# A change to a kernel

A Trainium2 kernel in raw Bass. Each change is traced through the code before it is run; then its result is given, and at the end why.

## The inputs

From the reference program:

~~~python
kernel_name = 'mk_gnn_resnorm_d2_gnn_r32_81ebd7'
~~~

The reference program's inputs, by name, type and shape:

~~~text
x: float32 [3125, 256]
src: int32 [53125]
dst: int32 [53125]
edge_attr_64: float32 [53125, 64]
edge_weight: float32 [53125]
L0_gnn_W1: float32 [256, 256]
L0_gnn_b1: float32 [256]
L0_gnn_W2: float32 [256, 256]
L0_gnn_b2: float32 [256]
L1_gnn_eps: float32 []
L1_gnn_ee_w1: float32 [64, 256]
L1_gnn_ee_b1: float32 [256]
L1_gnn_ee_w2: float32 [256, 256]
L1_gnn_ee_b2: float32 [256]
L1_gnn_w1: float32 [256, 1024]
L1_gnn_b1: float32 [1024]
L1_gnn_g1: float32 [1024]
L1_gnn_be1: float32 [1024]
L1_gnn_w2: float32 [1024, 1024]
L1_gnn_b2: float32 [1024]
L1_gnn_g2: float32 [1024]
L1_gnn_be2: float32 [1024]
L1_gnn_w3: float32 [1024, 256]
L1_gnn_b3: float32 [256]
L1_gnn_bn_g: float32 [256]
L1_gnn_bn_b: float32 [256]
~~~

## The kernel

This version passes the check below. Parts that the changes do not touch are left out, as marked.

~~~python
from contextlib import ExitStack
import concourse.bass as bass
from concourse import mybir
F32 = mybir.dt.float32
F32R = mybir.dt.float32r
I32 = mybir.dt.int32
ALU = mybir.AluOpType
ACT = mybir.ActivationFunctionType
AX_X = mybir.AxisListType.X
N, E, D, ED, H = 3125, 53125, 256, 64, 1024
P = 128
BLOCKS = -(-N // P)
# ... lines 13 to 34 left out
KD = D // 128
KH = H // 128
# ... lines 37 to 43 left out
def wait(eng, sem, value):
    if isinstance(value, int) and value <= 0:
        return
    eng.wait_ge(sem, value)
# ... lines 48 to 154 left out
    first = 1 if isinstance(b, int) and b == 0 else 0
# ... lines 156 to 172 left out
    first = 1 if isinstance(p, int) and p == 1 else 0
# ... lines 174 to 181 left out
def gnn_program(nc, x, xT, src, dst, weight, attrT, w1T, w2T, bias01, bias02, eps_in, ee_w1, ee_b1row, ee_b1,
# ... lines 183 to 187 left out
    with ExitStack() as keep:
# ... lines 189 to 375 left out
        with ExitStack() as cb:
            def s2(name, shape, dt):
                return sb(name, shape, dt, cb)
            def m2(name):
                return sem(name)
            def place(address):
                assert nc.sbuf_base <= address
                if nc.sbuf_base < address:
                    s2(f"unused{address}", [P, (address - nc.sbuf_base) // 4], F32)
                assert nc.sbuf_base == address
            assert nc.sbuf_base == weights_base
            w1_low = s2("w1_low", [128, KD, H], F32R)
            w2_low = s2("w2_low", [128, KH, H], F32R)
            w3_low = s2("w3_low", [128, KH, D], F32R)
            w1_high = s2("w1_high", [128, KD, H], F32R)
            a1 = s2("a1", [128, 2, KH, P], F32R)
            zero2 = s2("zero2", [P, P], F32)
            place(raw_base + 8 * 4 * D)
            bias_12 = s2("bias_12", [P, H + D], F32)
            bng, bnb = s2("bng", [P, D], F32), s2("bnb", [P, D], F32)
            h = s2("h", [P, D], F32)
            ident_r = s2("ident_r", [P, P], F32R)
            place(msg_base)
            w2_high = s2("w2_high", [128, KH, H], F32R)
            place(msg_base + 8 * 16 * D)
            grow = s2("grow", [P, TILES, 2 * D], F32R)
            hT = s2("hT", [128, 2, KD * P], F32R)
            place(spare_base)
            bias_0 = s2("bias_0", [P, H], F32)
            g1, be1 = s2("g1", [128, KH], F32), s2("be1", [128, KH], F32)
            g2, be2 = s2("g2", [128, KH], F32), s2("be2", [128, KH], F32)
            idx2 = [s2(f"idx2_{c}", [P, m], I32) for c, (_, m) in enumerate(CHUNKS)]
            bs = [s2(f"bs{n}", [P, 2, 6], F32) for n in range(2)]
            mv = [s2(f"mv{n}", [P, 8], F32) for n in range(2)]
            fs = s2("fs", [P, 6], F32)
            fm = s2("fm", [P, 8], F32)
            place(counts_base)
            t = s2("t", [P, D], F32)
            v = s2("v", [P, D], F32)
            x1f = s2("x1f", [P, D], F32)
            w3_high = s2("w3_high", [128, KH, D], F32R)
            own_table = {BLOCKS - 1: w3_high[:, 1:3, :], BLOCKS - 2: w3_high[:, 3:5, :]}
            aF1 = s2("aF1", [128, KH, P], F32)
            a2 = s2("a2", [128, 2, KH, P], F32R)
            aF = [s2("aF0", [128, KH, P], F32), aF1]
            zn = s2("zn", [P, H], F32)
            hbx = s2("hbx", [P, D], F32)
            assert nc.sbuf_base <= stores_base
            ps_s = psum("ps_s", [P, 512], cb)
            ps_z = [psum(f"ps_z{n}", [P, 2, 512], cb) for n in range(2)]
            ps_tr = psum("ps_tr", [128, 2, 512], cb)
            ps_y = psum("ps_y", [P, 512], cb)
            consts2, norms_in = m2("consts2"), m2("norms_in")
# ... lines 429 to 434 stand in the diff
            y_based = m2("y_based")
            banks_written = m2("banks_written")
            rebased = m2("rebased")
            last_high = m2("last_high")
            split_high = [m2(f"split_high{n}") for n in range(2)]
            idx2_ready = [m2(f"idx2_ready{c}") for c in range(3)]
            got = [m2(f"got{j}") for j in range(TILES)]
            hb_in, x1_in, x1_last_in = m2("hb_in"), m2("x1_in"), m2("x1_last_in")
            oh2_ready = m2("oh2_ready")
            sum_done = m2("sum_done")
            h_half, h_ready = m2("h_half"), m2("h_ready")
            h_summed, window_open, carried = m2("h_summed"), m2("window_open"), m2("carried")
            window_lanes = m2("window_lanes")
            h_turned = m2("h_turned")
            hT_high, hT_ready = m2("hT_high"), m2("hT_ready")
            z_done = [m2(f"z_done{n}") for n in range(2)]
            ln = [m2(f"ln{n}") for n in range(2)]
            std = [m2(f"std{n}") for n in range(2)]
            zn_ready = [[m2(f"zn_ready{n}_{half}") for half in range(2)] for n in range(2)]
            turned2 = [m2(f"turned2_{n}") for n in range(2)]
            relu_out = [m2(f"relu_out{n}") for n in range(2)]
            a_ready = [m2(f"a_ready{n}") for n in range(2)]
            y_done = m2("y_done")
            fin = m2("fin")
            fstd = m2("fstd")
            out_stored = m2("out_stored")
            FIRST_Z, LATE_Z = 5, 6
            AHEAD_GROUPS = 3
            SPLIT_SUM = 3
            LATE = 1
            LATE_SUM = 6
            LAST_SUM = SUMS - 1
            LN = 5
            FIN = 11
            X1_READ = 7
            pieces = [(w1_raw[:, k, :], w1_high[:, k, :], w1_low[:, k, :]) for k in range(KD)]
            pieces += [(w2_raw[:, k, :], w2_high[:, k, :], w2_low[:, k, :]) for k in range(KH)]
            pieces += [tuple(w[:, k:k + KH // 2, :] for w in (w3_raw, w3_high, w3_low)) for k in (0, KH // 2)]
            N_SPLIT = len(pieces)
            LAYER_1, LAYER_2 = 2 * KD, 2 * (KD + KH)
            FIRST_HALVES = LAYER_1 + KH
            def half_of(m):
                return (m // 2, m % 2) if m < LAYER_1 else (KD + (m - LAYER_1) % KH, (m - LAYER_1) // KH)
            def flat(part, half):
                if len(part.shape) == 3:
                    part = part.rearrange("p a b -> p (a b)")
                return part[:, half * 512:(half + 1) * 512]
            LAST = BLOCKS - 1
            def half_bank(m):
                if m < 4:
                    return ps_z[m // 2][:, m % 2, :]
                if m < 8:
                    return (ps_y[:, :], ps_tr[:, 1, :], ps_z[1][:, 0, :], ps_z[1][:, 1, :])[m - 4]
                if m < FIRST_HALVES:
                    return (ps_y[:, :], ps_z[1][:, 1, :])[m % 2]
                return (ps_z[0][:, 0, :], ps_z[0][:, 1, :], ps_y[:, :], ps_tr[:, 1, :])[(m - FIRST_HALVES) % 4]
            def half_bank_free(m):
                if m < 6:
                    return 0
                if m < 8:
                    return m - 3
                if m < FIRST_HALVES:
                    return 5 if m == 8 else m - 1
                if m < FIRST_HALVES + 4:
                    return FIRST_HALVES - 1 if m == FIRST_HALVES + 2 else 0
                return m - 3
# ... lines 501 to 861 left out
        def _(pe):
# ... lines 863 to 908 left out
            def count(acc, first, end, n, chain):
# ... lines 910 to 913 left out
                for a in range(first, end):
# ... lines 915 to 1007 left out
                products(path, last, 0)
                products(path, last, 1)
                turn(last)
                for part in range(KD, 3 * KD):
                    products(path, last, part)
            def general_program():
                pe.wait_ge(bias0_ready, 2)
                pe.wait_ge(prep, 3)
                pe.matmul(ps_sum[0][:, 0:D], zero_oh[:, :], r0[:, :], start=True, stop=True,
                          skip_group_check=True).then_inc(summed, NP)
                def general_block(b):
                    wait(pe, s_ready, b)
                    pe.matmul(ps_sum[0][:, 0:D], zero_oh[:, :], r0[:, :], start=True, stop=False,
                              skip_group_check=True)
                    pe.matmul(ps_sum[0][:, D:2 * D], zero_oh[:, :], r0[:, :], start=False, stop=False,
                              skip_group_check=True)
                    with pe.Fori(0, BLOCKS) as n:
                        q = b * BLOCKS + n
                        for k, (j0, m) in enumerate(PAIRS):
                            edge_layer(q, k, NP)
                            pe.wait_ge(oh_ready, NP * q + k + 1)
                            pe.wait_ge(message, NP * (q + 1) + k + 1)
                            for j in range(j0, j0 + m):
                                mm = add_tile(0, j, j, False, False)
                            mm.then_inc(summed, 1)
                    turn(b)
                    for part in range(3 * KD):
                        products(None, b, part)
                general_block(0)
                with pe.Fori(1, BLOCKS) as b:
                    general_block(b)
            def second_stage():
                def add_absent(p):
                    pe.wait_ge(counts_copied, 4)
                    for n in range(ABSENT_BLOCKS):
                        b = BLOCKS - ABSENT_BLOCKS + n
                        after(pe, dd_of, b, TABLE_MADE)
                        row = table_at(b, b % 2)[:, :, :].rearrange("p a d -> p (a d)")
                        if p == 1:
                            mm = pe.matmul(ps_s[:, :], counts[p][:, n * P:(n + 1) * P], row, start=False, stop=False,
                                           skip_group_check=True)
                            continue
                        for half in range(2):
                            mm = pe.matmul(ps_s[:, 0:D], counts[p][:, n * P:(n + 1) * P],
                                           row[:, half * D:(half + 1) * D], start=False,
                                           stop=n == ABSENT_BLOCKS - 1 and half == 1, skip_group_check=True)
                    mm.then_inc(absent_added, 1)
                def copy_highs(first, end):
                    for m in range(first, end):
# ... lines 1057 to 1064 stand in the diff
                    pe.wait_ge(*made)
                    pe.wait_ge(prep2, 3)
                    for bank in [ps_z[layer][:, n, :] for layer in range(2) for n in range(2)] + [ps_y[:, :]]:
                        for half in range(2):
                            mm = pe.matmul(bank[:, half * D:(half + 1) * D], zero2[:, :], lane[:, 0:D], start=half == 0,
                                           stop=half == 1, skip_group_check=True)
                    mm.then_inc(banks_written, 1)
                def add_tile(j, slot, start, stop):
                    return pe.matmul(ps_s[:, :], oh[:, slot, :], grow[:, j, :], start=start, stop=stop,
                                     skip_group_check=True)
                def add_window_tile(j, slot):
                    for half in range(2):
                        mm = pe.matmul(ps_y[:, D:2 * D], oh[:, slot, :], grow[:, j, half * D:(half + 1) * D],
                                       start=False, stop=False, skip_group_check=True)
                    return mm
                def first_step(path, c):
                    _, j0, m = path.steps[c]
                    for j in range(j0, j0 + m):
                        pe.wait_ge(got[j], 16)
                        for half in range(2):
                            mm = pe.matmul(ps_s[:, 0:D], oh[:, path.slot[c] + j - j0, :],
                                           grow[:, j, half * D:(half + 1) * D],
                                           start=c == 1 and j == j0 and half == 0, stop=False, skip_group_check=True)
                    if c == 1:
                        mm.then_inc(sum_done, 2)
                    elif c > 1:
                        mm.then_inc(sum_done, 1)
                    else:
                        mm.then_inc(sum_done, SUMS - LAST_PAIRS)
                def near_step(path, p, c):
                    span, j0, m = path.steps[c]
                    first, last = path.first_and_last(p)
                    if c == first[0]:
                        wait(pe, h_ready, p)
                    pe.wait_ge(oh2_ready, path.one_hots(p, c))
                    for j in range(j0, j0 + m):
                        kind = path.tile_kind(p, c, j)
                        if kind is None:
                            continue
                        if kind == WINDOW and (c, j) == path.first_window(p):
                            pe.wait_ge(window_open, p - WINDOWS + 1)
                        pe.wait_ge(got[j], 16 * path.fills(p + span, j))
                        if kind == LANES:
                            mm = add_tile(j, path.slot[c] + j - j0, (c, j) == first, (c, j) == last)
                        else:
                            mm = add_window_tile(j, path.slot[c] + j - j0)
                    if path.sum_inc(p, c) > 0:
                        mm.then_inc(sum_done, path.sum_inc(p, c))
                def turn_h(path, b):
                    pe.wait_ge(h_ready, b + 1)
                    wait(pe, relu_out[0 if path.skewed else 1], 2 * b)
# ... lines 1116 to 1132 left out
                def layer2(b, n, first=0, end=KH):
# ... lines 1134 to 1136 left out
                    for k in range(first, end):
# ... lines 1138 to 1141 left out
                    if end == KH:
                        mm.then_inc(z_done[1], 1)
                def layer2_with(b, n, w, first, end):
                    cols = slice(n * 512, (n + 1) * 512)
                    if w is w2_high:
                        if first == 0:
                            pe.wait_ge(z_open[1][n], b + 1)
                        for k in range(first, end):
# ... lines 1150 to 1154 left out
                    else:
                        for k in range(first, end):
                            mm = pe.matmul(ps_z[1][:, n, :], a1[:, 0, k, :], w[:, k, cols], start=False,
                                           stop=k == KH - 1, skip_group_check=True)
                        if end == KH:
# ... lines 1160 to 1169 left out
                                   [w[:, k, :] for w in (w3_high, w3_low)], k == KH - 1)
                    if half == 1:
                        mm.then_inc(y_done, 1)
                def turn_z(path, layer, b, half, free=None):
                    if free:
                        pe.wait_ge(relu_out[free[0]], 2 * free[1] + half + 1)
                    elif layer == 0:
                        pe.wait_ge(hT_ready, b + 1)
                        wait(pe, relu_out[1], 2 * (b - 1) + half + 1)
                    else:
                        pe.wait_ge(relu_out[0], 2 * b + half + 1)
                        if path.skewed and exists(b + 1):
                            pe.wait_ge(hT_ready, b + 2)
                    pe.wait_ge(zn_ready[layer][half], b + 1)
                    for c in range(4):
                        k = 4 * half + c
                        mm = pe.transpose(ps_tr[:, half, c * P:(c + 1) * P], zn[:, k * 128:(k + 1) * 128],
                                          ident[:, :])
                    mm.then_inc(turned2[layer], 1)
                def is_late(i):
                    return isinstance(i, int) and 0 < i <= LATE
                def sums(path, p, first, end):
                    for c in path.steps_at(p):
                        if first <= c < end:
                            near_step(path, p, c)
                def first_block(path):
                    pe.wait_ge(prep2, 3)
                    copy_highs(0, 2)
                    for c in (1, 2, 3, 0):
                        first_step(path, c)
                    add_absent(0)
                    pe.wait_ge(dd_end[-1], DD)
                    copy_highs(2, 4)
                    turn_h(path, 0)
                    copy_highs(4, 6)
                    pe.wait_ge(w_ready, LAYER_1 - 1)
                    layer1(0, 0)
                    copy_highs(6, 7)
                    pe.wait_ge(w_ready, LAYER_1)
                    layer1(0, 1)
                    copy_highs(7, 9)
                    for c in path.ahead[0:2]:
                        near_step(path, 1, c)
                    add_absent(1)
                    turn_z(path, 0, 0, 0)
                    pe.wait_ge(w_ready, 6)
                    turn_z(path, 0, 0, 1)
                    copy_highs(9, 11)
                    for c in path.ahead[2:]:
# ... lines 1219 to 1233 stand in the diff
                            near_step(path, 1, c)
                    pe.wait_ge(w_ready, FIRST_HALVES + KH // 2)
                def late_iteration(path, i):
                    if i > 1:
                        layer2(i - 1, 0)
                        sums(path, i, LATE_SUM, SUMS)
                    layer2(i - 1, 1, 0, KH // 2)
                    turn_h(path, i)
                    if i == 1:
                        pe.wait_ge(w_ready, LAYER_2)
                    layer2(i - 1, 1, KH // 2, KH)
                    layer1(i, 0)
                    layer1(i, 1)
                    sums(path, i + 1, 0, 2)
                    turn_z(path, 1, i - 1, 0)
                    turn_z(path, 1, i - 1, 1)
                    sums(path, i + 1, 2, LATE_SUM)
                    turn_z(path, 0, i, 0)
                    turn_z(path, 0, i, 1)
                    if i == 1:
                        pe.wait_ge(w3_lows, N_SPLIT - KD - KH)
                    layer3(i - 1, 0)
                    layer3(i - 1, 1)
                    if not is_late(i + 1):
                        sums(path, i + 1, LATE_SUM, SUMS)
                def iteration(path, i):
                    layer2(i - 1, 0)
                    turn_h(path, i)
                    layer2(i - 1, 1)
                    sums(path, i + 1, 0, 2)
                    layer1(i, 0)
                    layer1(i, 1)
                    turn_z(path, 1, i - 1, 0)
                    turn_z(path, 1, i - 1, 1)
                    sums(path, i + 1, 2, LAST_SUM)
                    turn_z(path, 0, i, 0)
                    sums(path, i + 1, LAST_SUM, SUMS)
                    layer3(i - 1, 0)
                    turn_z(path, 0, i, 1)
                    layer3(i - 1, 1)
                def last_blocks(path):
                    layer2(LAST - 1, 0, 0, KH // 2)
                    turn_h(path, LAST)
                    layer2(LAST - 1, 0, KH // 2, KH)
                    layer1(LAST, 0)
                    layer1(LAST, 1)
                    layer2(LAST - 1, 1, 0, FIRST_Z)
                    for half in range(2):
                        turn_z(path, 0, LAST, half, (1, LAST - 2))
# ... lines 1283 to 1307 left out
                def general_program():
                    enter((dd, DD * BLOCKS))
                    pe.wait_ge(w_ready, N_SPLIT)
# ... lines 1311 to 1350 left out
        def _(act):
# ... lines 1352 to 1356 left out
            def weight_highs(first, end):
                for whole, high_part, _ in pieces[first:end]:
                    act.activation(high_part, whole, ACT.Copy).then_inc(w_high, 1)
            def highs(path, q, n, k):
                j0, m = PAIRS[k]
                wait(act, summed, path.slot_free(q, k))
                for j in range(j0, j0 + m):
                    act.wait_ge(gathered[j], 16 * (q + (2 if path is General else 1)))
                    act.activation(msg[:, j, 0, 0:D], raw[:, j, :], ACT.Copy,
# ... lines 1366 to 1370 left out
            def turned(b):
                act.wait_ge(s_turned, b + 1)
                wait(act, edge_dense, b)
                act.activation(sT[:, :], ps_t[:, 0:4 * P], ACT.Copy).then_inc(sT_ready, 1)
            def leak(b):
                act.wait_ge(dense, b + 1)
                after(act, dd_of, b - 1, 1)
                act.activation(ol[:, :], ps_d[:, 0:D], ACT.Copy, scale=SLOPE).then_inc(da_of(b)[0], 1)
# ... lines 1379 to 1387 left out
            def table_high(b, par):
                after(act, dd_of, b, 9)
                act.activation(table_at(b, par)[:, 0, :], tb[:, :], ACT.Copy).then_inc(da_of(b)[0], 1)
            def open_dense(b):
                after(act, dd_of, b - 1, 1)
                act.activation(ps_d[:, 0:D], b0_all[:, :], ACT.Copy).then_inc(d_open, 1)
            def open_edge(b):
                after(act, dd_of, b - 1, HB_MADE)
                act.activation(ps_w[:, 0:D], eb2[:, :], ACT.Copy).then_inc(w_open, 1)
            def read_counts(chain, first, bank):
                cols = slice(first * P, (first + 2) * P)
                act.activation(counts[chain][:, cols], bank[:, D:2 * D], ACT.Copy).then_inc(counts_copied, 1)
                if chain == 1:
                    act.wait_ge(counts_copied, 2 - first // 2)
                    for half in range(2):
                        ins = act.activation(bank[:, D + half * P:D + (half + 1) * P], zero_oh[:, :], ACT.Copy)
# ... lines 1404 to 1473 left out
            def near_program(path):
# ... lines 1475 to 1486 left out
                act.activation(ident_r[:, :], ident[:, :], ACT.Copy).then_inc(prep2, 3)
# ... lines 1488 to 1517 left out
            def second_stage():
# ... lines 1519 to 1523 left out
                def open_z(layer, b, n):
                    wait(act, zn_ready[layer][n], b)
                    source = (bias_0, bias_12)[layer]
                    act.activation(ps_z[layer][:, n, :], source[:, n * 512:(n + 1) * 512], ACT.Copy)\
                       .then_inc(z_open[layer][n], 1)
                def open_y(b):
                    wait(act, fin, FIN * (b - 1) + 1)
                    act.activation(ps_y[:, 0:D], bias_12[:, H:H + D], ACT.Copy).then_inc(y_open, 1)
                def open_window(p):
                    wait(act, carried, p - WINDOWS)
                    act.activation(ps_y[:, D:2 * D], lane[:, 0:D], ACT.Copy, scale=0.0).then_inc(window_open, 1)
                def h_high(b):
                    act.wait_ge(h_turned, b + 1)
                    wait(act, z_done[0], 2 * b)
                    act.activation(hT[:, 0, :], ps_tr[:, 0, 0:KD * P], ACT.Copy).then_inc(hT_high, 1)
# ... lines 1539 to 1542 left out
                def normalize(layer, b, free=None):
# ... lines 1544 to 1550 left out
                    act.activation(zn[:, 0:512], z_of(layer, b)[:, 0, :], ACT.Identity,
                                   bias=mv[layer][:, 4:5], scale=mv[layer][:, 3:4]).then_inc(zn_ready[layer][0], 1)
                def relu_two(layer, b, half, first):
                    gg, bb = ((g1, be1), (g2, be2))[layer]
                    if first == 0:
                        if half == 0:
                            wait(act, a_ready[layer], 2 * b)
                        act.wait_ge(turned2[layer], 2 * b + half + 1)
                    for c in range(first, first + 2):
                        k = 4 * half + c
                        ins = act.activation(aF[layer][:, k, :], ps_tr[:, half, c * P:(c + 1) * P], ACT.Relu,
                                             bias=bb[:, k:k + 1], scale=gg[:, k:k + 1])
                    if first == 2:
                        ins.then_inc(relu_out[layer], 1)
                def relu(layer, b, half):
                    relu_two(layer, b, half, 0)
                    relu_two(layer, b, half, 2)
                def finish_std(b, n):
                    act.wait_ge(fin, FIN * b + (3, 9)[n])
                    act.activation(fm[:, 2 + n:3 + n], fm[:, 1:2] if n == 0 else fm[:, 5:6], ACT.Sqrt,
                                   bias=ln_eps[:, :]).then_inc(fstd, 1)
                def iteration(i):
                    if exists(i - 2):
                        finish_std(i - 2, 0)
                    if exists(i - 1):
                        open_y(i - 1)
                    if exists(i):
                        h_high(i)
                    if exists(i - 2):
                        finish_std(i - 2, 1)
                    if exists(i + 1):
                        open_window(i + 1)
                    if exists(i - 1):
                        deviation(1, i - 1)
                        normalize(1, i - 1)
                        if exists(i):
                            open_z(1, i, 0)
                        relu_two(1, i - 1, 0, 0)
                    if exists(i):
                        deviation(0, i)
                    if exists(i - 1):
                        relu_two(1, i - 1, 0, 2)
                    if exists(i):
                        normalize(0, i)
                    if exists(i - 1):
                        relu(1, i - 1, 1)
                    if exists(i):
                        relu(0, i, 0)
                        relu(0, i, 1)
                        if exists(i - 1):
                            open_z(1, i, 1)
                        if exists(i + 1):
                            open_z(0, i + 1, 0)
                            open_z(0, i + 1, 1)
                def late_iteration(i):
                    if i == 1:
                        act.wait_ge(bias_in[2], 16)
                    h_high(i)
                    if i + 1 == WINDOWS:
                        act.wait_ge(w_ready, LAYER_2)
                        act.wait_ge(window_lanes, 2)
                        open_window(WINDOWS)
# ... lines 1613 to 1620 stand in the diff
                    if exists(i - 2):
                        finish_std(i - 2, 0)
                    relu(0, i, 0)
                    relu(0, i, 1)
                    open_z(1, i, 1)
                    open_z(0, i + 1, 0)
                    open_z(0, i + 1, 1)
                    if exists(i - 2):
                        finish_std(i - 2, 1)
                def last_relu():
                    def high_quarter(quarter):
                        ks = slice(2 * quarter, 2 * quarter + 2)
                        act.wait_ge(relu_out[1], 2 * LAST + quarter + 1)
                        act.activation(a2[:, 0, ks, :], aF[1][:, ks, :], ACT.Copy).then_inc(last_high, 1)
                    act.wait_ge(z_done[1], 2 * BLOCKS)
                    for k in range(KH):
                        if k % 4 == 0:
                            act.wait_ge(turned2[1], 2 * LAST + k // 4 + 1)
                        ins = act.activation(aF[1][:, k, :], ps_tr[:, k // 4, (k % 4) * P:(k % 4 + 1) * P], ACT.Relu,
                                             bias=be2[:, k:k + 1], scale=g2[:, k:k + 1])
                        if k % 2 == 1:
                            ins.then_inc(relu_out[1], 1)
                        if k == 5:
                            finish_std(LAST - 1, 0)
                            high_quarter(2)
                    high_quarter(3)
                def open_last(n):
                    act.wait_ge(zn_ready[0][n], BLOCKS)
                    act.activation(z_of(1, LAST)[:, n, :], bias_12[:, n * 512:(n + 1) * 512], ACT.Copy)\
                       .then_inc(z_open[1][n], 1)
                def last_blocks():
                    h_high(LAST)
                    finish_std(LAST - 2, 0)
                    finish_std(LAST - 2, 1)
                    deviation(0, LAST)
                    normalize(0, LAST, (1, LAST - 2))
                    open_last(0)
                    relu(0, LAST, 0)
                    relu(0, LAST, 1)
                    open_last(1)
                    deviation(1, LAST - 1)
                    normalize(1, LAST - 1, (0, LAST))
                    relu(1, LAST - 1, 0)
                    relu(1, LAST - 1, 1)
                    deviation(1, LAST)
                    normalize(1, LAST, (1, LAST - 1))
                    last_relu()
# ... lines 1668 to 1673 stand in the diff
                    open_z(0, 0, 0)
                    act.wait_ge(w_ready, 2)
                    open_z(0, 0, 1)
                    h_high(0)
                    weight_highs(4, KD + KH - 2)
                    deviation(0, 0)
                    normalize(0, 0)
                    weight_highs(KD + KH - 2, KD + KH)
                    act.wait_ge(w_ready, 7)
                    act.wait_ge(bias_in[1], 16)
                    open_z(1, 0, 0)
# ... lines 1685 to 1694 stand in the diff
                    open_z(0, 1, 1)
                def near_program(path):
                    first_block()
                    for i in range(1, LATE + 1):
                        late_iteration(i)
                    with act.Fori(LATE + 1, BLOCKS - 2) as i:
                        iteration(i)
                    iteration(LAST - 1)
                    last_blocks()
                def general_program():
                    enter()
                    def general_block(b):
                        for layer in range(2):
                            for n in range(2):
                                open_z(layer, b, n)
                        open_y(b)
                        h_high(b)
                        for layer in range(2):
                            deviation(layer, b)
                            normalize(layer, b)
                            relu(layer, b, 0)
                            relu(layer, b, 1)
                        finish_std(b, 0)
                        finish_std(b, 1)
                    general_block(0)
                    with act.Fori(1, BLOCKS) as b:
                        general_block(b)
                return near_program, general_program
            second_near, second_general = second_stage()
            def near_stages(path):
                near_program(path)
                second_near(path)
            def general_stages():
                general_program()
                act.wait_ge(w_in, 16 * (KD + KH + 2))
                act.wait_ge(dd, DD * BLOCKS)
                weight_highs(0, N_SPLIT)
                second_general()
            choose(act, lvl, near_stages, general_stages)
        @block.vector
        def _(dve):
            dve.memset(attr[ED:ED + 1, :], 1.0).then_inc(ones_row, 1)
            dve.memset(ones_c[:, :], 1.0).then_inc(prep, 1)
            dve.memset(ln_eps[:, :], LN_EPS).then_inc(prep, 1)
            dve.memset(zero_oh[:, :], 0.0).then_inc(prep, 1)
            dve.wait_ge(edges_in, 16)
            dve.tensor_copy(dst_f[:, :, :], dst_i[:, :, :]).then_inc(prep, 1)
            dve.wait_ge(prep, 4)
            dve.wait_ge(pool_ready, 2)
            dve.tensor_tensor(rel[:, :, :].rearrange("p b j -> p (b j)"),
                              dst_f[:, :, :].rearrange("p b j -> p (b j)"), base[:, :], ALU.subtract)\
# ... lines 1746 to 1788 left out
            def near_oh(path, b, c, half=None):
# ... lines 1790 to 1792 left out
                first, end = {None: (0, m), 0: (0, m // 2), 1: (m // 2, m)}[half]
                if half != 1:
                    wait(dve, summed, SUMS * (b - 1) + c + 1)
                ins = equal(dve, oh[:, path.slot[c] + first:path.slot[c] + end, :],
                            lane[:, (1 - span) * P:(2 - span) * P], rel2[:, tile_cols(b + span, j0 + first, end - first)],
                            end - first)
                if end == m:
# ... lines 1800 to 1930 left out
            def near_program(path):
# ... lines 1932 to 1953 left out
                def tails(b, first, end):
                    for n in range(first, end):
                        tail(b, n, b % 2)
                def first_lows(first, end):
                    for m in range(first, end):
                        piece_at, half = half_of(m)
                        whole, _, low_part = (flat(part, half) for part in pieces[piece_at])
                        dve.wait_ge(w_copied, m + 1)
                        dve.tensor_tensor(low_part, whole, half_bank(m), ALU.subtract).then_inc(w_ready, 1)
# ... lines 1963 to 1972 left out
                tails(before, 7, 10)
                tails(last, 1, 2)
                tails(before, 10, 11)
                tails(before - 1, 11, DD + 1)
                tails(last, 2, 7)
                tails(before, 11, DD + 1)
                tails(last, 7, 10)
                first_lows(0, 1)
                tails(last, 10, DD + 1)
                first_lows(1, 2)
            def general_program():
                constants()
                dve.memset(bad[0:1, 0:1, 0:1, 0:1], 0.0).then_inc(message, NP)
                def general_block(b):
                    with dve.Fori(0, BLOCKS) as n:
                        q = b * BLOCKS + n
                        for k, (j0, m) in enumerate(PAIRS):
                            dve.wait_ge(summed, NP * q + k + 1)
                            equal(dve, oh[:, j0:j0 + m, :], lane[:, P:2 * P], dst2[:, tile_cols(n, j0, m)], m)\
                                .then_inc(oh_ready, 1)
                            dve.wait_ge(high, NP * q + k + 1)
                            for j in range(j0, j0 + m):
                                low_neighbour(n, j)
                            low_edge(k)
                    dve.wait_ge(oh_ready, NP * BLOCKS * (b + 1))
                    dve.tensor_scalar(dst_f[:, :, :], dst_f[:, :, :], float(-P), None, ALU.add)\
                       .then_inc(rel_ready, 1)
                    dve.wait_ge(rel_ready, b + 1)
                    take_s(b, NP * BLOCKS * (b + 1) + NP, 0)
                    for n in range(1, DD + 1):
                        tail(b, n, 0, 0)
                general_block(0)
                with dve.Fori(1, BLOCKS) as b:
                    general_block(b)
            def second_stage():
                def enter():
                    dve.memset(zero2[:, :], 0.0).then_inc(prep2, 1)
                    dve.tensor_copy(ident_r[:, :], ident[:, :]).then_inc(prep2, 2)
                def weight_lows(first, end):
                    for n in range(first, end):
                        whole, high_part, low_part = pieces[n]
                        dve.wait_ge(w_high, n + 1)
                        dve.tensor_tensor(low_part, whole, high_part.bitcast(F32), ALU.subtract).then_inc(w_ready, 1)
                def direct_lows(first, end):
                    for n in range(first, end):
                        whole, high_part, low_part = pieces[n]
                        dve.wait_ge(w_high, n + 1)
                        dve.tensor_tensor(low_part, whole, high_part.bitcast(F32), ALU.subtract).then_inc(w3_lows, 1)
                def weight_lows_from_copies(first, end):
# ... lines 2022 to 2028 stand in the diff
                def near_oh(path, p, group):
                    steps = [c for c in range(OH_GROUPS[group][0], OH_GROUPS[group][1] + 1) if c in path.steps_at(p)]
                    if not steps:
                        return
                    wait(dve, sum_done, SUMS * (p - 1) + steps[-1] + 1)
                    for c in steps:
                        span, j0, _ = path.steps[c]
                        for j in path.tiles(c):
                            kind = path.tile_kind(p, c, j)
                            if kind is None:
                                continue
                            at = (1 - span) * P
                            if kind == WINDOW:
                                at = 0 if span == 1 else 3 * P
                            slot = path.slot[c] + j - j0
                            ins = equal(dve, oh[:, slot:slot + 1, :], lane[:, at:at + P],
                                        rel2[:, tile_cols(block_at(p) + span, j, 1)], 1)
                    ins.then_inc(oh2_ready, path.one_hot_inc(p, steps))
                def make_window_lanes():
                    dve.wait_ge(oh2_ready, SUMS)
                    dve.tensor_copy(lane[:, 0:HALF], lane[:, P:P + HALF]).then_inc(window_lanes, 1)
                    dve.tensor_copy(lane[:, 3 * P:3 * P + HALF], lane[:, 2 * P:2 * P + HALF])
                    dve.tensor_copy(lane[:, 3 * P + HALF:4 * P], lane[:, P + HALF:2 * P]).then_inc(window_lanes, 1)
                    dve.wait_ge(window_lanes, 2)
                def take_h(b, steps, loaded, windows=True):
                    dve.wait_ge(sum_done, steps)
                    wait(dve, hb_in, 16 * loaded)
                    wait(dve, h_turned, b)
                    if isinstance(loaded, int) and loaded == 0:
                        dve.wait_ge(absent_added, 1)
                        dve.wait_ge(dd_end[-1], DD)
                        dve.tensor_tensor(h[:, :], ps_s[:, 0:D], hb_at(LAST, 0)[:, :], ALU.add).then_inc(h_ready, 1)
                        return
                    if windows and behind_window(b):
                        dve.wait_ge(carried, b - WINDOWS)
                    dve.tensor_tensor(h[:, :], ps_s[:, 0:D], hbx[:, :], ALU.add).then_inc(h_half, 1)
                    dve.wait_ge(h_half, loaded)
                    if not (windows and has_window(b)):
                        dve.tensor_tensor(h[:, :], ps_s[:, D:2 * D], h[:, :], ALU.add).then_inc(h_ready, 1)
                        return
                    dve.tensor_tensor(h[:, :], ps_s[:, D:2 * D], h[:, :], ALU.add).then_inc(h_summed, 1)
                    dve.wait_ge(h_summed, b - WINDOWS + 1)
                    dve.wait_ge(y_done, b - 1)
                    dve.tensor_tensor(h[HALF:P, :], ps_y[HALF:P, D:2 * D], h[HALF:P, :], ALU.add)\
                       .then_inc(h_ready, 1)
                def carry(b):
                    dve.wait_ge(hb_in, 16 * (b + 1))
                    dve.tensor_tensor(hbx[0:HALF, :], ps_y[0:HALF, D:2 * D], hbx[0:HALF, :], ALU.add)\
                       .then_inc(carried, 1)
# ... lines 2078 to 2095 left out
                def normalize(layer, b, free=None):
# ... lines 2097 to 2103 left out
                    dve.tensor_scalar(zn[:, 512:H], z_of(layer, b)[:, 1, :], m[:, 0:1], m[:, 3:4], ALU.subtract,
                                      ALU.mult).then_inc(zn_ready[layer][1], 1)
                def split(layer, b, half):
# ... lines 2107 to 2119 left out
                    dve.wait_ge(relu_out[layer], 2 * b + half + 1)
# ... lines 2121 to 2124 left out
                def last_split(quarter):
                    ks = slice(2 * quarter, 2 * quarter + 2)
                    if quarter < 2:
                        dve.wait_ge(z_done[1], 2 * BLOCKS)
                        dve.wait_ge(relu_out[1], 2 * LAST + quarter + 1)
# ... lines 2130 to 2169 left out
                def finish2(b, first=5, end=10):
# ... lines 2171 to 2175 left out
                    if end >= 8 and first <= 7:
                        step(b, 7, dve.scalar_tensor_tensor(v[:, :], v[:, :], 0.0, x1_of(b)[:, :], ALU.max, ALU.add))
                    if end == 10:
# ... lines 2179 to 2291 left out
                def first_block(path):
# ... lines 2293 to 2305 left out
                    weight_lows_from_copies(11, FIRST_HALVES)
# ... lines 2307 to 2310 left out
                    weight_lows_from_copies(FIRST_HALVES, FIRST_HALVES + 5)
# ... lines 2312 to 2314 left out
                    weight_lows_from_copies(FIRST_HALVES + 5, LAYER_2)
# ... lines 2316 to 2408 left out
~~~

## The check

Each version is built for the chip and then run in the instruction-level simulator with its race detector on. The run must end, and the outputs must be finite and agree with the reference within bounds. A version can fail by a data race, a semaphore race, a deadlock, NaN or inf, wrong values, a read of memory that it has not written, or a refusal by the build. The simulator fills memory that was never written with NaN and refuses most reads of bytes that still belong to an earlier tile. The race detector takes semaphore waits and drains, with what follows from them, as order. Queue order serves between TensorE's matmuls and transposes, except in the row-tile case below; on another engine it does not order a compute instruction's write after an earlier compute instruction's read, whatever the distance. It also counts as data races, when nothing orders them, two engines on one PSUM bank and 32-partition quadrant, reads included; two matmuls from different row tiles of one tiling mode into one bank and quadrant; and two Pool instructions in which different Q7 cores both read or both write the same 16 partitions, the cores being counted from each operand's start partition. A wait on an engine's compute instruction covers its earlier compute instructions. Most reads of SBUF or PSUM bytes last written under another tensor's name are refused, padding included.

## Change 1, to the kernel above

~~~diff
--- before.py
+++ after.py
@@ -429,6 +429,7 @@
             bias_in = [m2(f"bias_in{layer}") for layer in range(3)]
             w_high, w_copied, w_ready = m2("w_high"), m2("w_copied"), m2("w_ready")
             w3_lows = m2("w3_lows")
+            late_copied = m2("late_copied")
             prep2 = m2("prep2")
             z_open = [[m2(f"z_open{n}_{half}") for half in range(2)] for n in range(2)]
             y_open = m2("y_open")
@@ -1057,8 +1058,6 @@
                         piece_at, half = half_of(m)
                         pe.wait_ge(w_high, piece_at + 1)
                         wait(pe, w_ready, half_bank_free(m))
-                        if m == FIRST_HALVES + 3:
-                            pe.wait_ge(relu_out[0], 2)
                         pe.matmul(half_bank(m), ident_r[:, :], flat(pieces[piece_at][1], half), start=True, stop=True,
                                   skip_group_check=True).then_inc(w_copied, 1)
                 def enter(made):
@@ -1219,15 +1218,11 @@
                         near_step(path, 1, c)
                     copy_highs(11, FIRST_HALVES)
                     sums(path, 1, 1, 2)
-                    copy_highs(FIRST_HALVES, FIRST_HALVES + 4)
                     layer2_with(0, 0, w2_high, 0, KH // 2)
-                    copy_highs(FIRST_HALVES + 4, FIRST_HALVES + 5)
                     layer2_with(0, 0, w2_high, KH // 2, KH)
-                    copy_highs(FIRST_HALVES + 5, FIRST_HALVES + 6)
                     sums(path, 1, 2, LAST_PAIRS)
                     pe.wait_ge(w_ready, FIRST_HALVES)
                     layer2_with(0, 0, w2_low, 0, KH // 2)
-                    copy_highs(FIRST_HALVES + 6, LAYER_2)
                     layer2_with(0, 0, w2_low, KH // 2, KH)
                     for c in range(LAST_PAIRS, SUMS):
                         if c not in path.ahead:
@@ -1613,8 +1608,9 @@
                     deviation(1, i - 1)
                     normalize(1, i - 1)
                     open_z(1, i, 0)
-                    relu(1, i - 1, 0)
+                    relu_two(1, i - 1, 0, 0)
                     deviation(0, i)
+                    relu_two(1, i - 1, 0, 2)
                     normalize(0, i)
                     relu(1, i - 1, 1)
                     open_y(i - 1)
@@ -1668,6 +1664,19 @@
                     finish_std(LAST - 1, 1)
                     finish_std(LAST, 0)
                     finish_std(LAST, 1)
+                def copy_late_highs(first, end):
+                    for m in range(first, end):
+                        piece_at, half = half_of(m)
+                        if m == FIRST_HALVES:
+                            act.wait_ge(zn_ready[0][0], 1)
+                        if m == FIRST_HALVES + 1:
+                            act.wait_ge(zn_ready[0][1], 1)
+                        if m == FIRST_HALVES + 3:
+                            act.wait_ge(relu_out[0], 2)
+                        wait(act, w_ready, half_bank_free(m))
+                        act.wait_ge(w_high, piece_at + 1)
+                        act.activation(half_bank(m), flat(pieces[piece_at][1], half).bitcast(F32), ACT.Copy)\
+                           .then_inc(late_copied, 1)
                 def first_block():
                     act.wait_ge(bias_in[0], 64)
                     act.wait_ge(w_ready, 1)
@@ -1685,10 +1694,12 @@
                     act.wait_ge(consts2, 64)
                     relu(0, 0, 0)
                     relu(0, 0, 1)
+                    copy_late_highs(FIRST_HALVES, FIRST_HALVES + 4)
                     act.wait_ge(w_ready, FIRST_HALVES)
                     open_z(1, 0, 1)
                     act.wait_ge(absent_added, 2)
                     weight_highs(KD + KH, N_SPLIT)
+                    copy_late_highs(FIRST_HALVES + 4, LAYER_2)
                     act.wait_ge(w_ready, FIRST_HALVES + 5)
                     open_z(0, 1, 0)
                     act.wait_ge(w_ready, FIRST_HALVES + 6)
@@ -2022,7 +2033,10 @@
                     for m in range(first, end):
                         piece_at, half = half_of(m)
                         whole, _, low_part = (flat(part, half) for part in pieces[piece_at])
-                        dve.wait_ge(w_copied, m + 1)
+                        if m < FIRST_HALVES:
+                            dve.wait_ge(w_copied, m + 1)
+                        else:
+                            dve.wait_ge(late_copied, m - FIRST_HALVES + 1)
                         dve.tensor_tensor(low_part, whole, half_bank(m), ALU.subtract).then_inc(w_ready, 1)
                 rel2 = rel[:, :, :].rearrange("p b j -> p (b j)")
                 dst2 = dst_f[:, :, :].rearrange("p b j -> p (b j)")
~~~

### Trace

1. Hunks in order.
 - Names: adds semaphore `late_copied`.
 - `copy_highs` (PE): drops the `relu_out[0]` wait for m = FIRST_HALVES+3.
 - PE `first_block`: drops copies m = 12..19. These wrote `ps_z[0]`, `ps_y`, `ps_tr[:,1]` and incremented `w_copied`.
 - ACT `late_iteration`: `relu(1,i-1,0)` is cut in two around `deviation(0,i)`.
 - ACT `copy_late_highs`: new, writes the same banks and increments `late_copied`.
 - ACT `first_block`: calls it for 12..15 after `relu(0,0,1)`, and for 16..19 after `weight_highs(KD + KH, N_SPLIT)`.
 - DVE `weight_lows_from_copies`: m >= 12 waits on `late_copied`.

2. Numbers. KD=2 and KH=8, so LAYER_1=4, FIRST_HALVES=12, LAYER_2=20, N_SPLIT=12. `half_of(12..19)` gives pieces 2..9, half 1. Banks for 12..15: `ps_z[0][:,0]`, `ps_z[0][:,1]`, `ps_y`, `ps_tr[:,1]`; 16..19 repeat them. `half_bank_free`: 12→0, 13→0, 14→11, 15→0, 16→13, 17→14, 18→15, 19→16. DVE low m raises `w_ready` to m+1.

3. m=12, first access. Can ACT overwrite `ps_z[0][:,0]` while it is still read? DVE statistics precede the mean and deviation that `normalize(0,0)` uses. ACT's own read ends with `.then_inc(zn_ready[layer][0], 1)`, and the copy has `act.wait_ge(zn_ready[0][0], 1)`. ScalarE queue order alone would not order this write after the read; the wait does.
 m=13: DVE reads `z_of(layer, b)[:, 1, :]` and increments `zn_ready[0][1]`, which the copy waits for. PE finished layer1(0) before the statistics. Both close.

4. m=14, `ps_y`. The last user is m=10: PE wrote, DVE read, then `w_ready` became 11. ACT waits for 11, and DVE had waited for `w_copied` 11, so the PE write is covered too. Is `ps_y` used by block 1's sums? Window tiles wait for `window_open`. ACT's `open_window(WINDOWS)` in `late_iteration` follows `act.wait_ge(w_ready, LAYER_2)`, and p=1 gives no positive window count if WINDOWS is 2, the only value that i=1 can meet there.

5. m=15, `ps_tr[:,1]`. Transposes by PE ended before `turned2[0]`; the last reader is `relu(0,0,1)`, which raises `relu_out[0]` to 2, and the copy waits for 2. The wait moved from PE to ACT with the write. PE's `turn_h(1)` writes bank 0 of `ps_tr` and is independent of this one.

6. m=16..19. Copies wait for `w_ready` 13, 14, 15, 16, the ends of DVE's reads 12..15 of the same banks. DVE had waited for `late_copied` 1..4, so the earlier ACT writes are covered. Next users:
 - `open_z(0,1,0)` waits 17 and so follows DVE low 16.
 - `open_z(0,1,1)` waits 18 and follows low 17.
 - `open_y(0)` comes after `relu(1,0,1)`, hence after PE's `layer2(0,1,4..8)` behind `pe.wait_ge(w_ready, LAYER_2)`; low 18 is done.
 - `turn_z(1,0,1)` on PE also follows that wait; low 19 is done.

7. Source order. ACT reads `w2_high` written by ACT. `act.wait_ge(w_high, piece_at + 1)` covers 3..10, all raised by `weight_highs(4, 8)` and `(8, 10)` or before. PE lost its `w_high` waits for 12..19, but copies 4..11 already waited up to 10 for the same pieces, so `layer2_with(..., w2_high, ...)` keeps its cover.

8. has_written bits. ScalarE writes do not change them (the Trainium skill, PSUM page). Would the later bias plus `start=False` matmuls now overwrite the bias? `ps_z[0]` got full-bank `start=True` matmuls at m=0 and 1, and nothing printed between clears those bits without setting them. `ps_y` got one at m=10, all 512 columns and 128 partitions. So accumulation over `open_z(0,1,*)`, `open_y(0)` and the window columns still adds. `ps_tr` takes transposes, one per column range, and needs no seed. No value change results.

9. Value and legality. Identity times the rounded high equals the high; an ACT Copy of `.bitcast(F32)` gives the same fp32 value. DVE already reads `high_part.bitcast(F32)` elsewhere. Output is fp32, 512 columns, one bank; ScalarE may write PSUM. `w2_high[:, k, :]` is two-dimensional, so `flat` slices it to [128, 512].

10. Deadlock in the first block. ACT at m=14 needs low 10. PE reaches `copy_highs(9, 11)` after `turn_z`, needing `w_high` 10 at most, already raised, and `w_ready` freed by DVE. ACT then waits `w_ready` 12: PE copies 11, DVE lows it. `absent_added` 2 was raised before `turn_z(0,0,0)`. `weight_highs(10,12)` has no inner wait. DVE 12..15 needs `late_copied` 4, already issued; DVE 16 needs 5, which ACT reaches after waiting only for 12, 2 and 13. Copies 17..19 need `w_ready` 14..16. No cycle among the printed lines. PE then waits 16 and 20; both arrive. DVE lines between the three low groups are left out; PE's sums no longer stand behind copies 12..19, so waits there on `sum_done` are not made later by the PE queue.

11. Removed PE waits. The strongest was `w_ready` 16 in m=19; PE still waits `FIRST_HALVES` before the w2_low products and 16 at the end of the block. `turn_h(1)` on the skewed path waits `relu_out[0]` >= 2. Closed by those lines.

12. Semaphores. `late_copied` has one incrementing engine and one waiting engine; DVE waits for m-11 = 1..8, and exactly eight increments occur. `w_copied` stops at 12, and printed waiters go only to 12.

13. ACT late iteration. `relu_two(1,0,0,0)` then `deviation(0,1)` then `relu_two(1,0,0,2)`. `relu_out[1]` rises only after the second part. Can DVE wait for it before giving block 1's layer-0 statistics? `split(1,0,0)` waits `relu_out[1]` >= 1; if it stood before the statistics, a cycle would arise. DVE's late order is left out. PE issues `layer1(1,*)` before `turn_z(1,0,0)`, so the statistics' input exists before the relu can begin, and ACT's `iteration` uses exactly this split. Nothing printed makes the cycle. The second part has no `turned2` wait, but the first part's wait for 1 covers all four transposes of that half.

14. Weighing. Each new bank write closes; the riskiest is m=12/13 into `ps_z[0]`, closed by the two `zn_ready[0]` waits, with bits kept by the copies m=0 and 1. Residual risk is the unseen DVE order around the split relu. The forecast is a pass.

Verdict before the run: it passes the check (chance of passing: 83 in 100).

### Result

The version passed the check. It also gave the right result on a Trainium2 chip.

## Why change 1 passed

A near version deadlocked:

~~~text
DeadlockException: Deadlock detected!
simulate(): machine quiescent with 15 timeline(s) still parked — deadlock:
  Core 0: PE waits for DVE, DVE waits for ACT, ACT waits for PE.
  The program has branches, so an instruction said to be still to come may never run.
  Core 0: PE is stuck at I-12551 (EventSemaphore, just before kernel.py:1120): hT_ready (Sem235) is 0 and must be >= 1. DVE I-26364 (TensorTensor, kernel.
~~~

From that version to this one:

~~~diff
--- before.py
+++ after.py
@@ -429,6 +429,6 @@
             bias_in = [m2(f"bias_in{layer}") for layer in range(3)]
             w_high, w_copied, w_ready = m2("w_high"), m2("w_copied"), m2("w_ready")
+            w3_lows = m2("w3_lows")
             late_copied = m2("late_copied")
-            w3_lows = m2("w3_lows")
             prep2 = m2("prep2")
             z_open = [[m2(f"z_open{n}_{half}") for half in range(2)] for n in range(2)]
@@ -1665,6 +1665,4 @@
                     finish_std(LAST, 0)
                     finish_std(LAST, 1)
-                def first_block():
-                    act.wait_ge(bias_in[0], 64)
                 def copy_late_highs(first, end):
                     for m in range(first, end):
@@ -1680,4 +1678,6 @@
                         act.activation(half_bank(m), flat(pieces[piece_at][1], half).bitcast(F32), ACT.Copy)\
                            .then_inc(late_copied, 1)
+                def first_block():
+                    act.wait_ge(bias_in[0], 64)
                     act.wait_ge(w_ready, 1)
                     open_z(0, 0, 0)
@@ -1695,12 +1695,12 @@
                     relu(0, 0, 0)
                     relu(0, 0, 1)
+                    copy_late_highs(FIRST_HALVES, FIRST_HALVES + 4)
                     act.wait_ge(w_ready, FIRST_HALVES)
                     open_z(1, 0, 1)
-                    copy_late_highs(FIRST_HALVES, FIRST_HALVES + 4)
                     act.wait_ge(absent_added, 2)
                     weight_highs(KD + KH, N_SPLIT)
+                    copy_late_highs(FIRST_HALVES + 4, LAYER_2)
                     act.wait_ge(w_ready, FIRST_HALVES + 5)
                     open_z(0, 1, 0)
-                    copy_late_highs(FIRST_HALVES + 4, LAYER_2)
                     act.wait_ge(w_ready, FIRST_HALVES + 6)
                     open_z(0, 1, 1)
~~~

`copy_late_highs` makes ACT part of the loop in which DVE frees a bank and the next copy refills it. The placement of its calls could most easily break.

Low m raises `w_ready` to m+1 and, from m = 12, waits for `late_copied` m-11. `copy_late_highs(FIRST_HALVES + 4, LAYER_2)` therefore must precede `act.wait_ge(w_ready, FIRST_HALVES + 5)`: 17 needs low 16, which needs `late_copied` 5. Here it does. Copies 16 to 19 wait only for `w_ready` 13 to 16 and raised `w_high` values. Reuse is guarded by both `zn_ready[0]` waits, `relu_out[0]` 2 and `half_bank_free`. This comes from the code.

In the near version `def copy_late_highs` stands after `act.wait_ge(bias_in[0], 64)`. The rest of `first_block` became the tail of that uncalled helper, so `h_high(0)` was never issued. ACT went on to `late_iteration(1)`, likely stopping in `h_high(1)` for `h_turned` 2. The message fits: PE waits for `hT_ready` >= 1 at 0, DVE waits for ACT, ACT waits for PE. The ACT and DVE waits are not printed, so their names are likely.

The near version also put the call for 16 to 19 after the wait for 17. That would be a cycle by itself, but it is not what this run met (not run alone).

The trace in hindsight. Step 10 decided it: it walked ACT, PE and DVE through copies 12 to 19 and found no cycle. Steps 3 to 6 closed bank reuse and step 8 the written bits. Step 10 has one false phrase: ACT reaches copy 16 "after waiting only for 12, 2 and 13". Copy 16 also waits for `w_high` 7 (piece 6), already raised, so the finding stands. Step 4 rested on a guess about `WINDOWS`. Step 13 left open DVE's unprinted order around the split relu, and step 10 the DVE lines between the low groups; the pass settles that neither deadlocks on the branch that this run took.

To carry over. When copies move to an engine that also waits for their consumer's count, check that each copy is issued before the first wait whose value needs it, and that the new helper's definition has not swallowed the rest of the enclosing function.
